# A change to a kernel

A Trainium2 kernel in raw Bass. Each change is traced through the code before it is run; then its result is given, and at the end why.

## The inputs

The reference program's inputs, by name, type and shape:

~~~text
L0_attn_X: float32 [1, 1024, 256]
L0_attn_ln_w: float32 [256]
L0_attn_ln_b: float32 [256]
L0_attn_W_in: float32 [256, 768]
L0_attn_W_out: float32 [256, 256]
L0_ffn_Wg: float32 [8, 256, 256]
L0_ffn_Wu: float32 [8, 256, 256]
L0_ffn_Wd: float32 [8, 256, 256]
L0_ffn_Ga: float32 [2, 256, 64]
L0_ffn_Gb: float32 [2, 64, 256]
L0_ffn_Ua: float32 [2, 256, 64]
L0_ffn_Ub: float32 [2, 64, 256]
L0_ffn_Da: float32 [2, 256, 64]
L0_ffn_Db: float32 [2, 64, 256]
L0_ffn_Wr: float32 [256, 8]
L0_ffn_temperature: float32 [1]
L1_attn_Wq: float32 [256, 2048]
L1_attn_Wk: float32 [256, 2048]
L1_attn_Wv: float32 [256, 2048]
L1_attn_Wb: float32 [256, 16]
L1_attn_bb: float32 [16]
L1_attn_Wg: float32 [256, 2048]
L1_attn_Wo: float32 [2048, 256]
L1_attn_qconv_w: float32 [2048, 4]
L1_attn_qconv_b: float32 [2048]
L1_attn_kconv_w: float32 [2048, 4]
L1_attn_kconv_b: float32 [2048]
L1_attn_qn_w: float32 [128]
L1_attn_qn_b: float32 [128]
L1_attn_kn_w: float32 [128]
L1_attn_kn_b: float32 [128]
L1_ffn_gate_weight: float32 [16, 256]
L1_ffn_gate_up_weights: float32 [16, 352, 256]
L1_ffn_down_weights: float32 [16, 256, 176]
L1_ffn_shared_gate_up: float32 [704, 256]
L1_ffn_shared_down: float32 [256, 352]
~~~

## The kernel

This version passes the check below. Parts that the changes do not touch are left out, as marked.

~~~python
import math
from contextlib import ExitStack
import numpy as np
import concourse.bass as bass
import concourse.mybir as mybir
F32 = mybir.dt.float32
F32R = mybir.dt.float32r
BF16 = mybir.dt.bfloat16
ALU = mybir.AluOpType
ACT = mybir.ActivationFunctionType
AX = mybir.AxisListType.X
P = 128
T = 1024
NT = T // P
D = 256
DK = D // P
HALF = 512
EPS = 1e-5
class Scope:
    def __init__(self, nc, tag):
        self.nc, self.tag, self.ctx, self.numbers = nc, tag, ExitStack(), []
    def __enter__(self):
        self.ctx.__enter__()
        return self
    def __exit__(self, *a):
        return self.ctx.__exit__(*a)
    def sb(self, name, shape, dt=F32):
        return self.ctx.enter_context(self.nc.sbuf_tensor(f"{self.tag}_{name}", shape, dt))
    def ps(self, name, shape, dt=F32):
        return self.ctx.enter_context(self.nc.psum_tensor(f"{self.tag}_{name}", shape, dt))
    def sem(self, name):
        handle = self.ctx.enter_context(self.nc.semaphore(f"{self.tag}_{name}"))
        self.numbers.append(handle.num)
        return handle
# ... lines 35 to 37 left out
def matmul3(pe, out, w, x, start, stop):
    pe.matmul(out, w[0], x[0], start=start, stop=False)
    pe.matmul(out, w[0], x[1], start=False, stop=False)
    return pe.matmul(out, w[1], x[0], start=False, stop=stop)
# ... lines 42 to 45 left out
NH, DH = 16, 16
ROT = DH // 2
TERMS = 3
QROWS = TERMS * DH
PB = 8
MROWS = 2
SLOTS = 8
VW = 32
CW = DH + 1
GROUP = 4
NGROUP = NH // GROUP
# ... lines 57 to 73 stand in the diff
        row_max = s.sb("row_max", [P, NT, 2])
# ... lines 75 to 77 left out
        probs = s.sb("probs", [P, PB, T])
        later = s.sb("later", [P, 4, HALF])
        ctx_T = [s.sb(f"ctx_T{b}", [P, HALF]) for b in range(2)]
        whole, inv = s.sb("whole", [P, 2, 4, 2, 2, CW]), s.sb("inv", [P, 2, 4, 2])
        ps_q = [s.ps(f"rows_q{b}", [P, HALF]) for b in range(3)]
        ps_k = [s.ps(f"rows_k{b}", [P, HALF]) for b in range(3)]
        ps_ctx = s.ps("ctx", [P, HALF])
        ps_turn = s.ps("turn", [P, HALF])
        turn_max_ps = ps_turn[0:MROWS * NT, 0:P]
        piece_ps = ps_turn[:, 0:HALF // 2]
        inner = probs[:, 0:2, :].rearrange("p a (c d) -> p (a c) d", d=D)
# ... lines 89 to 94 left out
        sem = s.sem
        const_zeroed, const_ready = sem("const_zeroed"), sem("const_ready")
# ... lines 97 to 107 left out
        pieced, piece_copied, prepared = (sem(n) for n in ("pieced", "piece_copied", "prepared"))
        swapped = [sem(f"swapped{half}") for half in range(2)]
        stacked = [sem(f"stacked{b}") for b in range(SLOTS)]
        scored_q, maxed, whole_ready = sem("scored_q"), sem("maxed"), sem("whole_ready")
        ones_ready, ones_stacked = sem("ones_ready"), sem("ones_stacked")
        max_split, max_turned, max_copied, max_stacked = (
# ... lines 114 to 119 stand in the diff
        K_LAG, W_LAG = 13, 2
        U_MAX, U_CTX, U_NORM, U_COPY = 2, 3, 7, 7
        FIRST_TURN = NT + U_MAX
        SLOTS_ALL = NH + 2
        PIECE_AT = {n: divmod(n, 2) for n in range(12)}
# ... lines 125 to 131 stand in the diff
                w = kk - W_LAG
                yield (g // NT, g % NT, g if g < UNITS else None, kk if 0 <= kk < UNITS else None,
                       w // 2 if w % 2 and 0 < w < UNITS else None)
        def plain_half(n):
            return temps[n][:, 0, :] if n < 2 else later[:, n - 2, :]
        def stack_block(eng, h, m, block):
            first, n = BLOCK_ROWS[block]
            at = m * SIDE + h % GROUP * DH
# ... lines 140 to 154 left out
        with nc.Block() as block:
            @block.sync
            def _(sp):
# ... lines 158 to 195 left out
                for h in range(NH):
                    sp.wait_ge(max_copied, h + 1)
                    for side in range(2):
                        at = side * SIDE_ROWS + QROWS
# ... lines 200 to 203 left out
                    if other < NH:
                        if other >= GROUP:
                            sp.wait_ge(prepared, 2 * (other // GROUP))
# ... lines 207 to 214 stand in the diff
                def power(j):
# ... lines 216 to 276 left out
                def weigh_ctx(h):
                    pool.wait_ge(inverted, h + 1)
# ... lines 279 to 293 stand in the diff
                swap_weights()
# ... lines 295 to 297 left out
                for h in range(NH):
# ... lines 299 to 301 left out
                    if h in PREPARED_AFTER:
# ... lines 303 to 308 stand in the diff
                    weigh_ctx(h)
            @block.tensor
            def _(pe):
                def turn_table(n, half):
                    if n == 0 and half == 0:
                        pe.wait_ge(const_ready, 1)
# ... lines 315 to 318 left out
                def turn_ln():
                    pe.wait_ge(ln_loaded, 32)
                    pe.transpose(ps_ln, ln_rows[:, :], ident[0:2 * DK, 0:2 * DK]).then_inc(ln_turned, 1)
# ... lines 322 to 411 left out
                def weigh(w):
# ... lines 413 to 416 left out
                    for odd in range(2):
                        for b in range(2):
                            j = 2 * b + odd
                            i = pe.matmul(ps_ctx[j * VW:(j + 1) * VW, :], v[:, 2 * p + odd, h, :],
# ... lines 421 to 426 stand in the diff
                turn_inner(0)
# ... lines 428 to 438 left out
                for n, u, g, kk, w in units():
# ... lines 440 to 450 left out
                    if n * NT + u in PIECE_AT:
# ... lines 452 to 457 stand in the diff
                def copy_table(n, half):
                    act.wait_ge(table_turned, 2 * n + half + 1)
                    act.activation(tables[:, n, half * HALF:(half + 1) * HALF], ps_table[n][half][:, :], ACT.Copy,
                                   scale=half_scale[:, 0:1]).then_inc(table_ready, 1)
                def copy_ln():
                    act.wait_ge(ln_turned, 1)
                    act.activation(inner_wb[:, :, :].rearrange("p n k -> p (n k)"), ps_ln, ACT.Copy).then_inc(ln_copied, 1)
# ... lines 465 to 551 left out
            def _(dve):
# ... lines 553 to 586 left out
                def row_maxima(g):
                    h, u = divmod(g, NT)
                    r, half = divmod(u, 2)
                    for side in range(2):
                        n, tile = 2 * g + side, r + side * NT // 2
                        dve.wait_ge(scored_q, n + 1)
                        dve.tensor_reduce(row_max[:, tile, half:half + 1], ps_q[n % 3][:, :], axis=AX, op=ALU.max)\
                            .then_inc(maxed, 1)
# ... lines 595 to 601 left out
                def norm_ctx(h):
                    dve.wait_ge(ctx_summed, h + 1)
# ... lines 604 to 609 stand in the diff
                dve.memset(v[:, :, :, DH:DH + 1].rearrange("p a b c -> p (a b) c"), 1.0).then_inc(v_ones, 1)
# ... lines 611 to 624 left out
                low(0)
                low(1)
# ... lines 627 to 634 stand in the diff
    JOBS = 4
    def __init__(self, s, tag, ident, neg_half, x, xn, x_parts, acc, turned, second_norm=True):
        self.ident, self.neg_half, self.x, self.xn, self.parts = ident, neg_half, x, xn, x_parts
        self.acc = [b[:, :].rearrange("p (c d) -> p c d", c=2) for b in acc]
        self.turned = [b[:, :].rearrange("p (k t) -> p k t", k=DK) for b in turned]
        names = ("first", "second") if second_norm else ("first",)
        self.stats = {m: s.sb(f"{tag}_stats_{m}", [P, NT, 6]) for m in names}
        self.mean_var = {m: s.sb(f"{tag}_mean_var_{m}", [P, NT, 2]) for m in names}
        self.var_eps = {m: s.sb(f"{tag}_var_eps_{m}", [P, NT]) for m in names}
        self.rstd = {m: s.sb(f"{tag}_rstd_{m}", [P, NT]) for m in names}
        self.shift = {m: s.sb(f"{tag}_shift_{m}", [P, NT]) for m in names}
        (self.first_var, self.second_var, self.first_rstd, self.second_rstd, self.taken, self.shifted, self.xn_ready,
         self.x_fixed, self.x_turned, self.high_done, self.low_done) = (s.sem(f"{tag}_{n}") for n in (
             "first_var", "second_var", "first_rstd", "second_rstd", "taken", "shifted", "xn_ready",
             "x_fixed", "x_turned", "high_done", "low_done"))
# ... lines 650 to 671 left out
            i = dve.scalar_tensor_tensor(self.x[:, t, :], self.acc[j][:, c, :], self.rstd["first"][:, t:t + 1],
                                         self.x[:, t, :], ALU.mult, ALU.add)
# ... lines 674 to 681 left out
        cols = slice(2 * j * P, (2 * j + 2) * P)
# ... lines 683 to 694 left out
    def act_norm(self, act, j):
        act.wait_ge(self.shifted, j + 1)
        for t in range(2 * j, 2 * j + 2):
            i = act.activation(self.xn[:, t, :], self.x[:, t, :], ACT.Identity, scale=self.rstd["second"][:, t:t + 1],
                               bias=self.shift["second"][:, t:t + 1])
        i.then_inc(self.xn_ready, 1)
# ... lines 701 to 704 left out
    def act_high(self, act, j):
        cols = slice(2 * j * P, (2 * j + 2) * P)
        act.wait_ge(self.x_turned, j + 1)
        act.activation(self.parts[0][:, :, cols], self.turned[j], ACT.Copy).then_inc(self.high_done, 1)
    def pe_turn(self, pe, j, free, count):
        pe.wait_ge(self.xn_ready, j + 1)
        pe.wait_ge(free, count)
        for c in range(2):
            for k in range(DK):
                i = pe.transpose(self.turned[j][:, k, c * P:(c + 1) * P], self.xn[:, 2 * j + c, k * P:(k + 1) * P],
                                 self.ident[:, :])
        i.then_inc(self.x_turned, 1)
NE = 8
FE = 256
FK = FE // P
NL, RANK = 2, 64
# ... lines 721 to 727 left out
RING = 3
PART_RING = 4
def stream_of(load):
    return None if load in (6, 7) else load - 2 * (load > 7)
# ... lines 732 to 745 left out
def over(nc, s, name, shape):
    with Scope(nc, f"{s.tag}_raw") as under:
        raw = under.sb(name, shape)
    return raw, s.sb(f"{name}_low", shape, F32R)
# ... lines 750 to 794 stand in the diff
        w_high, w_split = sem("w_high"), sem("w_split")
        gate_done, up_done, gate_free, up_free = sem("gate_done"), sem("up_done"), sem("gate_free"), sem("up_free")
# ... lines 797 to 802 left out
        down_high, down_split = sem("down_high"), sem("down_split")
        high_done, low_dve, low_pool, used = sem("high_done"), sem("low_dve"), sem("low_pool"), sem("used")
        jobs = [(m, e) for e in range(NL) for m in range(3)]
        tiles = [FK * e + f for _, e in VISITS for f in range(FK)]
        SRC = NE * FK
        on_dve = [i < SRC or i - SRC in (0, 1, 2, 3, 11, 13, 15) for i in range(2 * SRC)]
# ... lines 809 to 814 stand in the diff
        def load_expert(e, dst, done):
            for m, W in enumerate((Wg, Wu)):
                sp.dma_start(dst[:, m, :, :], W[e].rearrange("(k p) f -> p k f", p=P)).then_inc(done, 16)
        def stream(n, visits):
            sp.wait_ge(up_done, FK * visits)
            load_expert(STREAMED[n % 6], ring[n % RING][0], raw_loaded[n % RING])
        def load_row(v):
            half, e = VISITS[v]
            if v >= 4:
                sp.wait_ge(weighted, FK * (v - 3))
# ... lines 825 to 843 left out
        for h in range(2):
            sp.dma_start(w_dram[:, h * HALF:(h + 1) * HALF], w_rows[h]).then_inc(rows_stored, 16)
# ... lines 846 to 850 left out
                stream(n, n + 2)
# ... lines 852 to 875 stand in the diff
                for k in range(FK):
                    at = (FK * m + k) * P
                    i = pe.transpose(bank[at // HALF][:, at % HALF:at % HALF + P], a_sb[:, m, k, :], ident[:, :])
            i.then_inc(a_turned, 1)
        def multiply_low_rank(n):
            m, e = jobs[n]
# ... lines 882 to 888 stand in the diff
                i = pe.matmul(ps_product[n % 2][:, k, :], a_T[rows, m, k, :], b_sb[rows, m, :], start=True, stop=True)
            i.then_inc(producted, 1)
        def score():
# ... lines 892 to 894 left out
            for half in range(2):
                cols = slice(half * HALF, (half + 1) * HALF)
# ... lines 897 to 905 left out
        def turn_weights():
            pe.wait_ge(w_ready, 1)
            for c in range(NT):
                i = pe.transpose(rows_ps[c // 4][:, c % 4 * P:(c % 4 + 1) * P], w[:, c, :], ident[:, :])
            i.then_inc(w_turned, 1)
# ... lines 911 to 918 stand in the diff
            for m, ps, free, done in ((0, ps_gate, gate_free, gate_done), (1, ps_up, up_free, up_done)):
# ... lines 920 to 926 left out
        def combine(i):
            half, n = i // SRC, tiles[i]
            if on_dve[i]:
                pe.wait_ge(low_dve, sum(on_dve[:i + 1]))
            else:
                pe.wait_ge(low_pool, i + 1 - sum(on_dve[:i + 1]))
# ... lines 933 to 935 left out
            if i < SRC and i % 4 == 0:
                pe.wait_ge(down_split, i // 4 + 1)
# ... lines 938 to 967 stand in the diff
                turn_weights()
# ... lines 969 to 983 left out
    def act_program(act, linear):
        def split_high(load):
            n = stream_of(load)
            if n is None:
# ... lines 988 to 1001 stand in the diff
            act.activation(flat[:, 0:HALF], bank[0][:, :], ACT.Copy)
            act.activation(flat[:, HALF:768], bank[1][:, 0:768 - HALF], ACT.Copy).then_inc(a_copied, 1)
        def copy_product(n):
            act.wait_ge(producted, n + 1)
            act.activation(product[n][:, :, :], ps_product[n % 2], ACT.Copy).then_inc(evacuated, 1)
        def copy_rows(done, count, out):
            for h in range(2):
                act.wait_ge(done, count(h))
                act.activation(w_rows[h], rows_ps[h], ACT.Copy).then_inc(out, 1)
        def silu(u):
            if u >= 2:
                act.wait_ge(up_free, u - 1)
# ... lines 1014 to 1024 stand in the diff
            if i >= PART_RING:
# ... lines 1026 to 1051 stand in the diff
                act.wait_ge(z_ready, 1)
# ... lines 1053 to 1091 left out
        for j in (2, 3):
            tail1.act_high(act, j)
        for j in (2, 3):
# ... lines 1095 to 1109 stand in the diff
            dve.wait_ge(up_done, u + 1)
            if u == 6:
                dve.wait_ge(added, len(jobs))
# ... lines 1113 to 1122 stand in the diff
            dve.tensor_tensor(parts[i % PART_RING][1][:, :], mids[:, tiles[i], half * HALF:(half + 1) * HALF],
                              parts[i % PART_RING][0][:, :].bitcast(F32), ALU.subtract).then_inc(low_dve, 1)
# ... lines 1125 to 1132 left out
        def router():
# ... lines 1134 to 1167 left out
            dve.tensor_tensor(fb[:, :, :], fb[:, :, :], col(none[:, :], NE), ALU.mult)
            dve.drain()
# ... lines 1170 to 1179 stand in the diff
        tail0.dve_second(dve, 1)
# ... lines 1181 to 1236 left out
    def pool_program(pool, linear):
        def add_product(n):
# ... lines 1239 to 1245 left out
            pool.tensor_tensor(dst, dst, product[n][:, :, :], ALU.add).then_inc(added, 1)
        def weigh(u):
# ... lines 1248 to 1252 left out
            pool.tensor_tensor(out, out, weight[v % 4][:, :], ALU.mult).then_inc(weighted, 1)
        def source(i):
            half = i // SRC
            pool.wait_ge(high_done, i + 1)
# ... lines 1257 to 1265 stand in the diff
        tail0.pool_second(pool, 1)
# ... lines 1267 to 1289 left out
LH = 16
# ... lines 1291 to 1295 left out
        self.ident, self.neg_half, self.w, self.x_parts, self.x_tail = ident, neg_half, w, x_parts, x_tail
        self.decay_dram, self.norm_row, self.norm_col, self.gated_out = decay_dram, norm_row, norm_col, gated_out
        self.wq, self.wk, self.wv, self.taps, self.wb, self.bias, self.early_loaded = early
        sb, ps, sem = s.sb, s.ps, s.sem
        self.parts = {m: [sb(f"part_{m}{q}", [P, DK, n], F32R) for q in range(2)]
                      for m, n in (("q", HD), ("k", HD), ("v", 2 * HD), ("b", LH), ("gate", HD))}
# ... lines 1302 to 1308 left out
        self.normed = [sb(f"normed_{m}", [P, NT, HD]) for m in "qk"]
# ... lines 1310 to 1325 left out
        bank = [self.pair[2][:, h * HALF:(h + 1) * HALF].rearrange("p (n c h) -> p n c h", c=NT, h=LH) for h in range(2)]
# ... lines 1327 to 1358 left out
        rows = self.decay_dram[n].rearrange("(h c) t -> h (c t)", h=LH)
# ... lines 1360 to 1390 left out
        for dram, rows in zip(self.decay_dram, self.sum_rows):
# ... lines 1392 to 1408 left out
        cols = slice(half * HALF, (half + 1) * HALF)
# ... lines 1410 to 1857 left out
        pool.affine_select(out=self.upto, in_=self.upto, compare_op=ALU.is_ge, fill=0.0, base=0,
                           pattern=[[1, P]], channel_multiplier=-1).then_inc(self.upto_ready, 1)
# ... lines 1860 to 1912 left out
RT = NX * FX // P
ST = -(-FS // P)
TILES = [RT + n for n in range(ST)] + list(range(RT))
NTILE = len(TILES)
TILE_ROWS = [min(P, FS - n * P) for n in range(ST)] + [P] * RT
W_RING, LOAD_RING, ROW_RING = 4, 2, 2
# ... lines 1919 to 1924 left out
            dve.scalar_tensor_tensor(self.x[:, t, :], self.acc[j][:, c, :], self.rstd["first"][:, t:t + 1],
                                     self.x[:, t, :], ALU.mult, ALU.add)
# ... lines 1927 to 1931 left out
    def __init__(self, s, ident, gate_weight, earlier, x_parts, w_dram, space, scratch, banks, gw_ps):
        self.ident, self.gate_weight, self.earlier, self.x_parts, self.w_dram = ident, gate_weight, earlier, x_parts, w_dram
        self.greater, self.same, self.w_rows = scratch
        self.gw, self.order = space
        self.gw_parts = [s.sb(f"gw_part{q}", [P, DK, NX], F32R) for q in range(2)]
        self.w = s.sb("w", [P, NT, NX])
        self.mask = s.sb("mask", [P, NT, NX])
        self.total = s.sb("total", [P, NT])
        self.gw_ps = gw_ps.rearrange("p (k n) -> p k n", k=DK)
        self.rows_ps = [b[0:NX, :] for b in banks]
        self.logits = banks[0][:, 0:NT * NX].rearrange("p (c n) -> p c n", c=NT)
        (self.loaded, self.gw_turned, self.gw_copied, self.rows_scored, self.rows_copied, self.scored, self.shifted,
         self.exped, self.w_ready, self.turned, self.rows_ready, self.stored) = (s.sem(name) for name in (
             "r_loaded", "gw_turned", "gw_copied", "rows_scored", "rows_copied", "scored", "shifted",
             "exped", "w_ready", "turned", "rows_ready", "stored"))
# ... lines 1947 to 1961 left out
        for half in range(2):
# ... lines 1963 to 1978 left out
        for half in range(2):
# ... lines 1980 to 1998 left out
        before = self.order[:, :, :].rearrange("p (o i) j -> p o i j", o=1).to_broadcast(shape)
# ... lines 2000 to 2025 left out
        at = (n - RT) * P
        k = min(P, FS - at)
        gu = shared_gu.rearrange("(m f) d -> m f d", m=2)
        for m, what in enumerate(("gate", "up")):
# ... lines 2030 to 2034 left out
    for e, r, k, rows in expert_pieces(n):
        for m, what in enumerate(("gate", "up")):
# ... lines 2037 to 2039 left out
    at = n * P
# ... lines 2041 to 2045 left out
def late_block(nc, ident, neg_half, x, x_parts, gated, w_o, space, router_sources, w_dram, weights, store):
    w_o_raw, w_o_low, w_o_loaded = w_o
    with Scope(nc, "late") as s:
# ... lines 2049 to 2063 left out
        xn = mids[:, RT - 2:RT, :].rearrange("p a (c d) -> p (a c) d", d=D)
        scratch = [mids[:, b:b + 2, :].rearrange("p a (c i j) -> p (a c) i j", i=NX, j=NX) for b in (RT - 7, RT - 5)]
        scratch.append(mids[0:NX, RT - 3, :])
        bank = [s.ps(f"bank{n}", [P, HALF]) for n in range(8)]
# ... lines 2068 to 2071 left out
        gate_weight, earlier = router_sources
        router = TopRouter(s, ident, gate_weight, earlier, x_parts, w_dram, (gw, order.rearrange("p (a b) -> p a b", a=NX)),
                           scratch, bank[4:6], bank[7][:, 0:DK * NX])
        sem = s.sem
        o_high, o_split = sem("o_high"), sem("o_split")
        out_high, out_low_dve, out_low_pool, out_used = (sem(f"out_{n}") for n in ("high", "low_dve", "low_pool", "used"))
        sum_high, sum_low_dve, sum_low_pool, sum_used = (sem(f"sum_{n}") for n in ("high", "low_dve", "low_pool", "used"))
        loaded = [sem(f"loaded{b}") for b in range(LOAD_RING)]
        row_loaded = [sem(f"row_loaded{b}") for b in range(ROW_RING)]
        w_turned, d_turned, w_high, d_high, w_split, d_split = (
            sem(n) for n in ("w_turned", "d_turned", "w_high", "d_high", "w_split", "d_split"))
        gate_done, up_done, gate_taken, up_taken, weighted, stored = (
            sem(n) for n in ("gate_done", "up_done", "gate_taken", "up_taken", "weighted", "y_stored"))
        PASSES = ((0, 4), (4, 2), (6, 2))
# ... lines 2086 to 2511 left out
def network(nc, a, rope_table, earlier_table, out):
# ... lines 2513 to 2521 left out
    with Scope(nc, "net") as net:
        ident = net.sb("ident", [P, P])
        neg_half = net.sb("neg_half", [P, 2 * NT])
# ... lines 2525 to 2531 stand in the diff
            lin_wv_both = early.sb("lin_w_v", [P, 2, DK, 2 * HD])
# ... lines 2533 to 2535 left out
            lin_loaded = early.sem("lin_loaded")
# ... lines 2537 to 2553 left out
            with Scope(nc, "s0") as s:
                xn = s.sb("xn", [P, NT, D])
                w_outs, golden_loaded = over(nc, s, "w_out", [P, DK, D]), s.sem("golden_loaded")
# ... lines 2557 to 2579 stand in the diff
            with Scope(nc, "s2") as s:
                gated = s.sb("gated", [P, LH, T])
                w_o, w_o_loaded = over(nc, s, "w_o", [P, LH, D]), early.sem("w_o_loaded")
                w = {m: a[f"L1_attn_W{n}"] for m, n in (("q", "q"), ("k", "k"), ("v", "v"), ("gate", "g"))}
                with Scope(nc, "lin") as lin:
                    linear = LinearAttention(lin, ident=ident, neg_half=neg_half, w=w, x_parts=x_parts, x_tail=golden.tail,
                                             decay_dram=decay_sums, norm_row=norm_row, norm_col=norm_col, gated_out=gated,
                                             early=(lin_wq, lin_wk, lin_wv, lin_taps, lin_wb, lin_bias, lin_loaded))
# ... lines 2588 to 2621 left out
~~~

## The check

Each version is built for the chip and then run in the instruction-level simulator with its race detector on. The run must end, and the outputs must be finite and agree with the reference within bounds. A version can fail by a data race, a semaphore race, a deadlock, NaN or inf, wrong values, a read of memory that it has not written, or a refusal by the build. The simulator fills memory that was never written with NaN and refuses most reads of bytes that still belong to an earlier tile.

## Change 1, to the kernel above

~~~diff
--- before.py
+++ after.py
@@ -57,17 +57,23 @@
 SIDE = GROUP * DH
 BLOCK_ROWS = ((0, 2 * DH), (2 * DH, DH))
 SIDE_ROWS = P // 2
-def attention_block(nc, x, xn, context, ident, identb, neg_half, xT, tables, temps, sources, prefetch):
+class GoldenFirst:
+    def __init__(self, ring, w_out, w_out_loaded, raw_loaded, parts):
+        self.ring, self.w_out, self.w_out_loaded, self.raw_loaded = ring, w_out, w_out_loaded, raw_loaded
+        self.high = [parts[0][:, b, :].rearrange("p (m k f) -> p m k f", m=2, k=DK) for b in range(2)]
+        self.ctx_parts = [parts[1][:, n, :] for n in range(2)]
+def attention_block(nc, x, xn, context, ident, neg_half, xT, tables, parts, w_v, sources, golden, golden_sources):
     x_tiles, ln_w, ln_b, w_in, rope_table = sources
+    w_v, w_out_high = w_v
+    temps = [golden.ring[b][0][:, :, :, :].rearrange("p m k f -> p m (k f)") for b in range(2)]
+    load_w_out, load_ring = golden_sources
     with Scope(nc, "attn") as s:
         ln_rows, inner_wb = s.sb("ln_rows", [2 * DK, P]), s.sb("inner_wb", [P, 2, DK])
         rope = s.sb("rope", [P, NT, 2, ROT // 2])
         half_scale = s.sb("half_scale", [P, 1])
         w_qk, w_swap = s.sb("w_qk", [P, DK, NGROUP, 2 * SIDE]), s.sb("w_swap", [P, DK, 2 * SIDE])
-        w_v = s.sb("w_v", [P, DK, D])
         stats, mean_var = s.sb("stats", [P, NT, 6]), s.sb("mean_var", [P, NT, 2])
         var, rstd, shift = s.sb("var", [P, NT, 2]), s.sb("rstd", [P, NT, 2]), s.sb("shift", [P, NT])
-        parts = [s.sb(f"part{b}", [P, 2, T], F32R) for b in range(2)]
         v = s.sb("v", [P, NT, NH, VW])
         q_stack, k_stack = s.sb("q_stack", [P, SLOTS, HALF], F32R), s.sb("k_stack", [P, SLOTS, T], F32R)
         minus_ones = s.sb("minus_ones", [MROWS, T], F32R)
@@ -114,6 +120,8 @@
             sem(n) for n in ("max_split", "max_turned", "max_copied", "max_stacked"))
         scored_k, exped = sem("scored_k"), sem("exped")
         summed, ctx_copied = sem("summed"), sem("ctx_copied")
+        early_turned, early_high, early_split, ring_high, w_out_split = (
+            sem(n) for n in ("early_turned", "early_high", "early_split", "ring_high", "w_out_split"))
         ctx_turned, ctx_taken, ctx_summed, inverted, normed = (
             sem(n) for n in ("ctx_turned", "ctx_taken", "ctx_summed", "inverted", "normed"))
         UNITS = NT * NH
@@ -125,7 +133,9 @@
         SWAPPED_AFTER = {1: 2, 2: 3, 6: 4, 7: 5}
         PREPARED_AFTER = {0: 0, 1: 1, 2: 2, 3: 3, 7: 4, 8: 5}
         FIRST_STACKED = 3
-        PREFETCH_AFTER = 14
+        W_OUT_AFTER, RING_AFTER = 10, 13
+        EARLY_AT = {UNITS + 1: ("turn", 0), UNITS + 2: ("rows", 0), UNITS + 3: ("rows", 1),
+                    UNITS + 4: ("project", 0), UNITS + 5: ("project", 1), UNITS + 7: ("turn", 1)}
         def units():
             for g in range(SLOTS_ALL * NT):
                 kk = g - K_LAG
@@ -207,8 +217,11 @@
                         stack_head(other)
                     if h in SWAPPED_AFTER:
                         swap(SWAPPED_AFTER[h])
-                    if h == PREFETCH_AFTER:
-                        prefetch(sp)
+                    if h == W_OUT_AFTER:
+                        load_w_out(sp)
+                    if h == RING_AFTER:
+                        sp.wait_ge(prepared, 6)
+                        load_ring(sp)
             @block.gpsimd
             def _(pool):
                 one = dict(scalar1=1.0, scalar2=0.0, op0=ALU.mult, op1=ALU.add)
@@ -279,15 +292,19 @@
                     out = context[:, :, h * DH:(h + 1) * DH].rearrange("p (b c) d -> p c b d", b=2)
                     weights = inv[:, h % 2, :, :].rearrange("p c (b o) -> p c b o", o=1).to_broadcast((P, 4, 2, DH))
                     pool.tensor_tensor(out, whole[:, h % 2, :, :, 0, 0:DH], weights, ALU.mult).then_inc(normed, 1)
+                def split_w_out():
+                    w_out, w_out_low = golden.w_out
+                    pool.wait_ge(golden.w_out_loaded, 16)
+                    pool.tensor_scalar(w_out_high[:, :, :], w_out[:, :, :], **one)
+                    pool.drain()
+                    pool.tensor_tensor(w_out_low[:, :, :], w_out[:, :, :], w_out_high[:, :, :].bitcast(F32), ALU.subtract)\
+                        .then_inc(w_out_split, 1)
                 pool.memset(ident[:, :], 0.0)
-                pool.memset(identb[:, :], 0.0)
                 pool.memset(neg_half[:, :], -0.5).then_inc(const_zeroed, 1)
                 pool.wait_ge(const_zeroed, 1)
                 pool.drain()
-                for m in (ident, identb):
-                    i = pool.affine_select(out=m[:, :], in_=m[:, :], compare_op=ALU.not_equal, fill=1.0,
-                                           base=0, pattern=[[-1, P]], channel_multiplier=1)
-                i.then_inc(const_ready, 1)
+                pool.affine_select(out=ident[:, :], in_=ident[:, :], compare_op=ALU.not_equal, fill=1.0,
+                                   base=0, pattern=[[-1, P]], channel_multiplier=1).then_inc(const_ready, 1)
                 rope_tables()
                 power(0)
                 power(1)
@@ -303,6 +320,8 @@
                         prepare(PREPARED_AFTER[h])
                     if h >= 2:
                         add_ctx(h - 2)
+                    if h == NH - 2:
+                        split_w_out()
                 weigh_ctx(NH - 3)
                 for h in (NH - 2, NH - 1):
                     add_ctx(h)
@@ -421,6 +440,26 @@
                                           probs[:, (2 * w + odd) % PB, b * HALF:(b + 1) * HALF],
                                           start=(p == 0), stop=(p == NT // 2 - 1))
                     i.then_inc(summed, 1)
+                def turn_early(half):
+                    if half == 0:
+                        pe.wait_ge(maxed, 2 * UNITS)
+                        pe.wait_ge(normed, NH // 2)
+                    else:
+                        pe.wait_ge(early_split, 1)
+                    for c in range(4):
+                        i = pe.transpose(ps_q[2][:, c * P:(c + 1) * P], context[:, 4 * half + c, 0:P], ident[:, :])
+                    i.then_inc(early_turned, 1)
+                def add_rows(j):
+                    for c in range(2):
+                        pe.matmul(ps_q[j][:, c * D:(c + 1) * D], ident[:, :], xn[:, 2 * j + c, :], start=(c == 0), stop=False)
+                def project_early(j):
+                    if j == 0:
+                        pe.wait_ge(early_split, 1)
+                        pe.wait_ge(w_out_split, 1)
+                    for c in range(2):
+                        rows = slice((2 * j + c) * P, (2 * j + c + 1) * P)
+                        matmul3(pe, ps_q[j][:, c * D:(c + 1) * D], [q[:, rows] for q in golden.ctx_parts],
+                                [q[:, 0, :] for q in (w_out_high, golden.w_out[1])], False, False)
                 turn_table(0, 0)
                 turn_table(0, 1)
                 turn_ln()
@@ -452,6 +491,9 @@
                         project_piece(*PIECE_AT[n * NT + u])
                     if w is not None:
                         weigh(w)
+                    if n * NT + u in EARLY_AT:
+                        what, j = EARLY_AT[n * NT + u]
+                        {"turn": turn_early, "rows": add_rows, "project": project_early}[what](j)
                 turn_ctx(NH - 1)
             @block.scalar
             def _(act):
@@ -604,6 +646,20 @@
                     if h >= 2:
                         dve.wait_ge(normed, h - 1)
                     dve.reciprocal(inv[:, h % 2, :, :], whole[:, h % 2, :, :, 0, DH]).then_inc(inverted, 1)
+                def split_ring(b):
+                    raw, low = (q[:, :, :, :] for q in golden.ring[b])
+                    high = golden.high[b]
+                    dve.wait_ge(golden.raw_loaded[b], 32)
+                    dve.tensor_copy(high, raw).then_inc(ring_high, 1)
+                    dve.wait_ge(ring_high, b + 1)
+                    dve.tensor_tensor(low, raw, high.bitcast(F32), ALU.subtract)
+                def split_early(half):
+                    cols = slice(half * HALF, (half + 1) * HALF)
+                    high, low = (q[:, cols] for q in golden.ctx_parts)
+                    dve.wait_ge(early_turned, half + 1)
+                    dve.tensor_copy(high, ps_q[2][:, :]).then_inc(early_high, 1)
+                    dve.wait_ge(early_high, half + 1)
+                    dve.tensor_tensor(low, ps_q[2][:, :], high.bitcast(F32), ALU.subtract).then_inc(early_split, 1)
                 dve.memset(minus_ones[:, :].bitcast(F32), -1.0).then_inc(ones_ready, 1)
                 dve.memset(v[:, :, :, DH:VW].rearrange("p a b c -> p (a b) c"), 0.0)
                 dve.drain()
@@ -627,8 +683,14 @@
                 for n, u, g, kk, w in units():
                     if g is not None:
                         row_maxima(g)
-                    if u == U_NORM and 3 <= n:
+                    if u == U_NORM and 3 <= n < NH:
                         norm_ctx(n - 3)
+                split_early(0)
+                split_ring(0)
+                norm_ctx(NH - 3)
+                split_early(1)
+                split_ring(1)
+                norm_ctx(NH - 2)
                 norm_ctx(NH - 1)
     return s.numbers
 class Tail:
@@ -750,45 +812,44 @@
 class Programs:
     def __init__(self, sp, pe, act, dve, pool, tail, numbers):
         self.sp, self.pe, self.act, self.dve, self.pool, self.tail, self.numbers = sp, pe, act, dve, pool, tail, numbers
-def golden_programs(nc, ident, neg_half, x, xn, context, x_parts, w_outs, experts_raw, weights, lora, earlier, w_dram, prefetch, used_numbers):
+def golden_programs(nc, ident, neg_half, x, xn, context, x_parts, first, w_out_high, w_down_high_last, experts_raw, weights, lora, earlier, w_dram, prefetch, used_numbers):
     Wg, Wu, Wd, Wr, temperature = weights
     ring, fixed, raw_loaded = experts_raw
-    w_out, w_out_low = w_outs
+    high, ctx_early, w_out_low = first.high, first.ctx_parts, first.w_out[1]
     with Scope(nc, "gold") as s:
         w_down, w_down_low = over(nc, s, "w_down", [P, NE * FK, D])
-        w_down_high = s.sb("w_down_high", [P, NE * FK, D], F32R)
+        w_down_high_first = s.sb("w_down_high", [P, NE * FK // 2, D], F32R)
         gated = [xn[:, 2 * b:2 * b + 2, :].rearrange("p c d -> p (c d)") for b in range(2)]
         weight = [s.sb(f"weight{b}", [P, HALF]) for b in range(4)]
-        high = [s.sb(f"high{b}", [P, 2, DK, FE], F32R) for b in range(2)]
         wr = s.sb("wr", [P, DK, NE])
         wr_parts = [s.sb(f"wr_part{q}", [P, DK, NE], F32R) for q in range(2)]
         temp, inv_temp = s.sb("temp", [P, 1]), s.sb("inv_temp", [P, 1])
         order = s.sb("order", [P, NE, NE])
         z, ez, dist, w, fb, zone, mask = (s.sb(n, [P, NT, NE]) for n in ("z", "ez", "dist", "w", "fb", "zone", "mask"))
         total, none = s.sb("total", [P, NT]), s.sb("none", [P, NT])
-        with Scope(nc, "gold_first") as first:
-            ctx_high, ctx_low = (first.sb(f"ctx_{n}", [P, DK, T], F32R) for n in ("high", "low"))
-            first.sb("between", [P, 6, T])
-            a_sb, a_T = first.sb("a", [P, 3, FK, P]), first.sb("a_T", [P, 3, FK, P])
-            b_sb = first.sb("b", [P, 3, FE])
-            product = [first.sb(f"product_sb{b}", [P, FK, FE]) for b in range(6)]
+        with Scope(nc, "gold_first") as under:
+            ctx_late = [under.sb(f"ctx_{n}", [P, T], F32R) for n in ("high", "low")]
+            under.sb("between", [P, 8, T])
+            a_sb, a_T = under.sb("a", [P, 3, FK, P]), under.sb("a_T", [P, 3, FK, P])
+            b_sb = under.sb("b", [P, 3, FE])
+            product = [under.sb(f"product_sb{b}", [P, FK, FE]) for b in range(6)]
         mids = s.sb("mids", [P, NE * FK, T])
         with Scope(nc, "gold_second") as second:
-            w_out_high = second.sb("w_out_high", [P, DK, D], F32R)
             greater, same = (second.sb(n, [P, NT, NE, NE]) for n in ("greater", "same"))
         parts = [[s.sb(f"part{m}{b}", [P, HALF], F32R) for m in range(2)] for b in range(PART_RING)]
-        bank = [s.ps(f"bank{n}", [P, HALF]) for n in range(8)]
+        banks = [s.ps(f"bank{n}", [P, HALF]) for n in range(8)]
+        bank = banks[4:8] + banks[0:4]
         w_rows = [weight[2 + h][0:NE, :] for h in range(2)]
         tail0 = Tail(s, "tail0", ident, neg_half, x, context, x_parts, bank[4:8], bank[0:4])
-        tail1 = Tail(s, "tail1", ident, neg_half, x, context, x_parts, [bank[n] for n in (6, 2, 7, 3)],
-                     [bank[n] for n in (0, 4, 1, 5)])
+        tail1 = Tail(s, "tail1", ident, neg_half, x, context, x_parts, [banks[n] for n in (6, 2, 7, 3)],
+                     [banks[n] for n in (0, 4, 1, 5)])
         ps_gate, ps_up = [bank[4], bank[0]], [bank[5], bank[1]]
         ps_product = [bank[n][:, :].rearrange("p (k f) -> p k f", k=FK) for n in (2, 3)]
         rows_ps = [bank[n][0:NE, :] for n in (6, 7)]
         logits = bank[2][:, 0:NT * NE].rearrange("p (c n) -> p c n", c=NT)
         sem = s.sem
         ctx_turned, ctx_high_done, ctx_low_done = sem("ctx_turned"), sem("ctx_high_done"), sem("ctx_low_done")
-        w_out_split, summed0 = sem("w_out_split"), sem("summed0")
+        summed0 = sem("summed0")
         a_loaded, a_turned, a_copied = sem("a_loaded"), sem("a_turned"), sem("a_copied")
         producted, evacuated, added = sem("producted"), sem("evacuated"), sem("added")
         fixed_loaded, down_loaded = sem("fixed_loaded"), sem("down_loaded")
@@ -809,6 +870,12 @@
         CHUNKS = (1, 2, 3, 0)
         def raw_of(load):
             return fixed[load - 6][0] if load in (6, 7) else ring[stream_of(load) % RING][0]
+        def down_chunk(n):
+            c = slice(4 * CHUNKS[n], 4 * CHUNKS[n] + 4)
+            at = 4 * (CHUNKS[n] % 2)
+            return w_down[:, c, :], (w_down_high_first, w_down_high_last)[CHUNKS[n] // 2][:, at:at + 4, :], w_down_low[:, c, :]
+        def down_tile(n):
+            return (w_down_high_first, w_down_high_last)[n // 8][:, n % 8, :], w_down_low[:, n, :]
         def low_of(load):
             return fixed[load - 6][1] if load in (6, 7) else ring[stream_of(load) % RING][1]
     def sp_program(sp):
@@ -852,24 +919,21 @@
         prefetch(sp)
     def pe_program(pe, linear):
         def turn_context(h):
-            for k in range(DK):
-                for c in range(4):
-                    i = pe.transpose(bank[2 * h + k][:, c * P:(c + 1) * P], context[:, 4 * h + c, k * P:(k + 1) * P],
-                                     ident[:, :])
-                i.then_inc(ctx_turned, 1)
+            for c in range(4):
+                i = pe.transpose(bank[2 * h + 1][:, c * P:(c + 1) * P], context[:, 4 * h + c, P:2 * P], ident[:, :])
+            i.then_inc(ctx_turned, 1)
         def add_residual(j):
             for c in range(2):
                 pe.matmul(tail0.acc[j][:, c, :], ident[:, :], xn[:, 2 * j + c, :], start=(c == 0), stop=False)
-        def project_context(j):
-            pe.wait_ge(ctx_low_done, 2 * (j // 2) + 2)
-            if j == 0:
-                pe.wait_ge(w_out_split, 1)
+        def project_context(j, k):
+            if k == 1:
+                pe.wait_ge(ctx_low_done, j // 2 + 1)
             for c in range(2):
                 rows = slice((2 * j + c) * P, (2 * j + c + 1) * P)
-                for k in range(DK):
-                    i = matmul3(pe, tail0.acc[j][:, c, :], [q[:, k, rows] for q in (ctx_high, ctx_low)],
-                                [q[:, k, :] for q in (w_out_high, w_out_low)], False, c == 1 and k == DK - 1)
-            i.then_inc(summed0, 1)
+                i = matmul3(pe, tail0.acc[j][:, c, :], [q[:, rows] for q in (ctx_early, ctx_late)[k]],
+                            [q[:, k, :] for q in (w_out_high, w_out_low)], False, k == 1 and c == 1)
+            if k == 1:
+                i.then_inc(summed0, 1)
         def turn_low_rank():
             pe.wait_ge(a_loaded, 16 * 4 * len(lora))
             for m in range(3):
@@ -882,7 +946,7 @@
             rows = slice(e * RANK, (e + 1) * RANK)
             if n == 0:
                 pe.wait_ge(a_copied, 1)
-                pe.wait_ge(ctx_low_done, 4)
+                pe.wait_ge(ctx_low_done, 2)
             if n >= 2:
                 pe.wait_ge(evacuated, n - 1)
             for k in range(FK):
@@ -911,8 +975,8 @@
         def unit(v, f):
             half, load, u = VISITS[v][0], LOAD_OF_VISIT[v], FK * v + f
             cols = slice(half * HALF, (half + 1) * HALF)
-            if f == 0:
-                pe.wait_ge(w_split, load + 1)
+            if f == 0 and load >= 2:
+                pe.wait_ge(w_split, load - 1)
             if u == 0:
                 pe.wait_ge(tail0.low_done, 2)
                 pe.wait_ge(tail0.taken, 2)
@@ -938,30 +1002,31 @@
             for c in range(4):
                 j = 2 * half + c // 2
                 o = matmul3(pe, tail1.acc[j][:, c % 2, :], [q[:, c * P:(c + 1) * P] for q in parts[i % PART_RING]],
-                            [q[:, n, :] for q in (w_down_high, w_down_low)],
+                            down_tile(n),
                             i % SRC == 0 and c % 2 == 0, i % SRC == SRC - 1 and c % 2 == 1)
             o.then_inc(used, 1)
         turn_context(0)
         turn_context(1)
-        add_residual(0)
-        add_residual(1)
-        project_context(0)
-        project_context(1)
-        turn_low_rank()
+        project_context(0, 1)
+        project_context(1, 1)
         add_residual(2)
         add_residual(3)
+        project_context(2, 0)
+        project_context(3, 0)
+        project_context(2, 1)
+        project_context(3, 1)
+        turn_low_rank()
         multiply_low_rank(0)
         multiply_low_rank(1)
-        project_context(2)
-        project_context(3)
         tail0.pe_turn(pe, 0, a_copied, 1)
         multiply_low_rank(2)
+        tail0.pe_turn(pe, 1, a_copied, 1)
         multiply_low_rank(3)
-        tail0.pe_turn(pe, 1, a_copied, 1)
-        multiply_low_rank(4)
-        multiply_low_rank(5)
         for v in range(len(VISITS)):
             unit(v, 0)
+            if v == 0:
+                multiply_low_rank(4)
+                multiply_low_rank(5)
             if v == 2:
                 turn_scores()
             if v == 7:
@@ -988,14 +1053,11 @@
                 act.wait_ge(added, 3 * (load - 6) + 2)
             else:
                 act.wait_ge(raw_loaded[n % RING], 32 * (n // RING + 1))
-            if load >= 2:
-                act.wait_ge(up_done, FK * ((load if load < 8 else load + 2) - 1))
+            act.wait_ge(up_done, FK * ((load if load < 8 else load + 2) - 1))
             act.activation(high[load % 2][:, :, :, :], raw_of(load)[:, :, :, :], ACT.Copy).then_inc(w_high, 1)
         def context_high(h):
-            for k in range(DK):
-                act.wait_ge(ctx_turned, 2 * h + k + 1)
-                act.activation(ctx_high[:, k, h * HALF:(h + 1) * HALF], bank[2 * h + k][:, :], ACT.Copy)\
-                    .then_inc(ctx_high_done, 1)
+            act.wait_ge(ctx_turned, h + 1)
+            act.activation(ctx_late[0][:, h * HALF:(h + 1) * HALF], bank[2 * h + 1][:, :], ACT.Copy).then_inc(ctx_high_done, 1)
         def copy_low_rank():
             act.wait_ge(a_turned, 1)
             flat = a_T[:, :, :, :].rearrange("p m k t -> p (m k t)")
@@ -1014,11 +1076,11 @@
             act.wait_ge(gate_done, u + 1)
             act.activation(gated[u % 2], ps_gate[u % 2][:, :], ACT.Silu).then_inc(gate_free, 1)
         def down_part(n):
-            c = slice(4 * CHUNKS[n], 4 * CHUNKS[n] + 4)
+            raw, high_part, _ = down_chunk(n)
             if n == 0:
                 act.wait_ge(down_loaded, 16)
                 act.wait_ge(added, len(jobs))
-            act.activation(w_down_high[:, c, :], w_down[:, c, :], ACT.Copy).then_inc(down_high, 1)
+            act.activation(high_part, raw, ACT.Copy).then_inc(down_high, 1)
         def source(i):
             half = i // SRC
             act.wait_ge(weighted, i + 1)
@@ -1026,26 +1088,26 @@
                 act.wait_ge(used, i - PART_RING + 1)
             act.activation(parts[i % PART_RING][0][:, :], mids[:, tiles[i], half * HALF:(half + 1) * HALF], ACT.Copy)\
                 .then_inc(high_done, 1)
-        split_high(0)
         context_high(0)
         context_high(1)
-        split_high(1)
         copy_low_rank()
+        tail0.act_norm(act, 0)
         copy_product(0)
+        tail0.act_norm(act, 1)
+        tail0.act_high(act, 0)
         copy_product(1)
-        tail0.act_norm(act, 0)
-        tail0.act_high(act, 0)
+        tail0.act_high(act, 1)
         copy_product(2)
-        tail0.act_norm(act, 1)
-        tail0.act_high(act, 1)
-        for n in range(3, len(jobs)):
-            copy_product(n)
+        copy_product(3)
         tail0.act_fix(act, 0)
         tail0.act_fix(act, 1)
         for v in range(len(VISITS)):
             if 1 <= v and v + 1 < len(VISITS) and LOAD_OF_VISIT[v + 1] > max(LOAD_OF_VISIT[:v + 1]):
                 split_high(LOAD_OF_VISIT[v + 1])
             silu(2 * v)
+            if v == 0:
+                copy_product(4)
+                copy_product(5)
             if v == 0:
                 tail0.act_norm(act, 2)
             if v == 3:
@@ -1095,15 +1157,14 @@
             tail1.act_fix(act, j)
     def dve_program(dve, linear):
         def split_low(load):
-            dve.wait_ge(w_high, load + 1)
+            dve.wait_ge(w_high, load - 1)
             dve.tensor_tensor(low_of(load)[:, :, :, :], raw_of(load)[:, :, :, :], high[load % 2][:, :, :, :].bitcast(F32),
                               ALU.subtract).then_inc(w_split, 1)
         def context_low(h):
             cols = slice(h * HALF, (h + 1) * HALF)
-            for k in range(DK):
-                dve.wait_ge(ctx_high_done, 2 * h + k + 1)
-                dve.tensor_tensor(ctx_low[:, k, cols], bank[2 * h + k][:, :], ctx_high[:, k, cols].bitcast(F32),
-                                  ALU.subtract).then_inc(ctx_low_done, 1)
+            dve.wait_ge(ctx_high_done, h + 1)
+            dve.tensor_tensor(ctx_late[1][:, cols], bank[2 * h + 1][:, :], ctx_late[0][:, cols].bitcast(F32), ALU.subtract)\
+                .then_inc(ctx_low_done, 1)
         def hidden(u):
             half = VISITS[u // FK][0]
             dve.wait_ge(gate_free, u + 1)
@@ -1113,10 +1174,9 @@
             dve.tensor_tensor(mids[:, tiles[u], half * HALF:(half + 1) * HALF], gated[u % 2], ps_up[u % 2][:, :],
                               ALU.mult).then_inc(up_free, 1)
         def down_part(n):
-            c = slice(4 * CHUNKS[n], 4 * CHUNKS[n] + 4)
+            raw, high_part, low_part = down_chunk(n)
             dve.wait_ge(down_high, n + 1)
-            dve.tensor_tensor(w_down_low[:, c, :], w_down[:, c, :], w_down_high[:, c, :].bitcast(F32),
-                              ALU.subtract).then_inc(down_split, 1)
+            dve.tensor_tensor(low_part, raw, high_part.bitcast(F32), ALU.subtract).then_inc(down_split, 1)
         def source(i):
             half = i // SRC
             dve.wait_ge(high_done, i + 1)
@@ -1170,10 +1230,8 @@
             yield dve.tensor_tensor(w[:, :, :], w[:, :, :], fb[:, :, :], ALU.add)
             dve.drain()
             yield normalise(w[:, :, :]).then_inc(w_ready, 1)
-        split_low(0)
         context_low(0)
         context_low(1)
-        split_low(1)
         tail0.dve_first(dve, 0, summed0, 1)
         tail0.dve_first(dve, 1, summed0, 2)
         tail0.dve_second(dve, 0)
@@ -1257,9 +1315,6 @@
             pool.tensor_tensor(parts[i % PART_RING][1][:, :], mids[:, tiles[i], half * HALF:(half + 1) * HALF],
                                parts[i % PART_RING][0][:, :].bitcast(F32), ALU.subtract).then_inc(low_pool, 1)
         pool.sem_clear(range(min(used_numbers), max(used_numbers) + 1))
-        pool.tensor_scalar(w_out_high[:, :, :], w_out[:, :, :], 1.0, 0.0, ALU.mult, ALU.add)
-        pool.drain()
-        pool.tensor_tensor(w_out_low[:, :, :], w_out[:, :, :], w_out_high[:, :, :].bitcast(F32), ALU.subtract).then_inc(w_out_split, 1)
         tail0.pool_first(pool, 0)
         tail0.pool_first(pool, 1)
         tail0.pool_second(pool, 0)
@@ -2525,7 +2580,6 @@
         x = net.sb("x", [P, NT, D])
         x_parts_raw, x_parts = zip(*(over(nc, net, f"x_part{m}", [P, DK, T]) for m in range(2)))
         with Scope(nc, "early") as early:
-            identb = early.sb("identb", [P, P], BF16)
             norm_row = early.sb("norm_row", [P, 2, HD])
             norm_col = early.sb("norm_col", [P, 4])
             lin_wq, lin_wk = ([early.sb(f"lin_w_{m}{b}", [P, DK, HD]) for b in range(2)] for m in "qk")
@@ -2557,23 +2611,24 @@
                 ring = [over(nc, s, f"ring{b}", [P, 2, DK, FE]) for b in range(RING - 1)]
                 raw_loaded = [s.sem(f"raw_loaded{b}") for b in range(RING)]
                 context = s.sb("context", [P, NT, D])
-                def prefetch_golden(sp):
+                parts = [s.sb(f"part{b}", [P, 2, T], F32R) for b in range(2)]
+                w_v = over(nc, s, "w_v", [P, DK, D])
+                first = GoldenFirst(ring, w_outs, golden_loaded, raw_loaded, parts)
+                def load_w_out(sp):
                     sp.dma_start(w_outs[0][:, :, :], by_tiles(a["L0_attn_W_out"])).then_inc(golden_loaded, 16)
+                def load_ring(sp):
                     for b in range(RING - 1):
                         for m, W in enumerate((a["L0_ffn_Wg"], a["L0_ffn_Wu"])):
                             sp.dma_start(ring[b][0][:, m, :, :], by_tiles(W[STREAMED[b]])).then_inc(raw_loaded[b], 16)
-                    sp.wait_ge(golden_loaded, 16)
-                    for b in range(RING - 1):
-                        sp.wait_ge(raw_loaded[b], 32)
                 attention_numbers = attention_block(
-                    nc, x, xn, context, ident, identb, neg_half, xT=x_parts_raw[0], tables=x_parts_raw[1],
-                    temps=[r[0][:, :, :, :].rearrange("p m k f -> p m (k f)") for r in ring],
+                    nc, x, xn, context, ident, neg_half, xT=x_parts_raw[0], tables=x_parts_raw[1], parts=parts, w_v=w_v,
                     sources=(by_tiles(a["L0_attn_X"][0]), a["L0_attn_ln_w"].rearrange("(k p) -> k p", p=P),
                              a["L0_attn_ln_b"].rearrange("(k p) -> k p", p=P), by_tiles(a["L0_attn_W_in"]), rope_table),
-                    prefetch=prefetch_golden)
+                    golden=first, golden_sources=(load_w_out, load_ring))
                 ring.append(over(nc, s, "ring2", [P, 2, DK, FE]))
                 fixed = [over(nc, s, f"fixed{e}", [P, 2, DK, FE]) for e in range(NL)]
-                golden = golden_programs(nc, ident, neg_half, x, xn, context, x_parts, w_outs, (ring, fixed, raw_loaded),
+                golden = golden_programs(nc, ident, neg_half, x, xn, context, x_parts, first, w_v[1],
+                             parts[1][:, :, :].rearrange("p m (a d) -> p (m a) d", d=D), (ring, fixed, raw_loaded),
                              [a[f"L0_ffn_{n}"] for n in ("Wg", "Wu", "Wd", "Wr", "temperature")],
                              [(a[f"L0_ffn_{m}a"], a[f"L0_ffn_{m}b"]) for m in "GUD"], earlier_table, gold_w, prefetch_linear,
                              attention_numbers)
~~~

### Trace

1. Hunks, in order.
- `GoldenFirst`: `high[b]` = `parts[0][:, b, :]`, `ctx_parts[n]` = `parts[1][:, n, :]`; `parts` and `w_v` leave the attention scope.
- Five new semaphores, `W_OUT_AFTER` 10, `RING_AFTER` 13, `EARLY_AT` slots 129 to 135.
- SP: two loads replace the prefetch.
- Pool: `split_w_out` at h = 14; `identb` goes.
- PE: `turn_early` into `ps_q[2]`; `add_rows`, `project_early` into `ps_q[0]`, `ps_q[1]`.
- DVE: `split_ring`, `split_early`; `norm_ctx` 13 and 14 move.
- Golden: `w_down_high` halved, `ctx_late`, `bank` rotated by 4, `down_chunk`, `down_tile`.
- Golden PE, ACT, DVE, Pool: k = 0 work (but for `project_context(2, 0)` and `(3, 0)`) and splits 0, 1 removed, waits recounted, order changed.
- `network`: `parts` and `over(..., "w_v")` in `s0`; SP's closing waits removed.

2. Removed waits. SP waited on `golden_loaded` 16 and `raw_loaded[b]` 32. Pool now waits `w_out_loaded, 16` and DVE `raw_loaded[b], 32` (two DMAs of 16) before the first reads. `load_ring` overwrites `temps`; `sp.wait_ge(prepared, 6)` covers the six entries of `PREPARED_AFTER`.

3. Does the attention tail deadlock? UNITS = 128, g runs to 143. Head h's last `weigh` is at g = 8h + 22; with `U_CTX` = 3 and the final `turn_ctx(NH - 1)`, head h turns in slot h + 3: head 12 at g = 123, 13 at 131, 14 at 139. The loop lines that place this are left out.
- g = 129: `maxed` 256 comes from `row_maxima(127)`, which precedes `norm_ctx(12)`; `normed` 8 came earlier.
- g = 132: `early_split` 1 needs DVE past `norm_ctx(12)`, hence `add_ctx(12)` at Pool h = 14, hence g = 123. `w_out_split` follows that call and needs the load at SP h = 10.
- `split_ring(0)` needs `max_copied` 14, from slot 14.
- `norm_ctx(13)` needs g = 131; `split_early(1)` needs g = 135, which waits only `early_split` 1.
Every wait points to an earlier PE slot.

4. PSUM in the tail. `maxed` 256 means every `tensor_reduce` has left all three `ps_q` banks before g = 129, 130, 131 write them. `turn_early(1)` overwrites `ps_q[2]` after `early_split` 1, raised by its last reader. Columns `0:P` of `context` are heads 0 to 7, matching `normed` 8. In `add_rows`, c = 0 starts and clears the bank's bits, c = 1 overwrites columns 256:512, and `project_early` adds. Who last writes `xn` is left out.

5. Do the new writes into `parts` hit the stack DMAs? `split_early(0)` and `split_ring(0)` follow `row_maxima(127)`, which waited `scored_q` 256; head 15's scores need its stacked rows. The `stacked` wait itself is left out. DVE's read of its own `high` is held by `early_high` 1, 2 and `ring_high` 1, 2. Shapes: 1024 = 2·2·256 per `high[b]`. All outputs are 4-byte SBUF, and each instruction takes at most one PSUM input.

6. `w_out_high` lies over raw `w_v`. Pool writes it after `add_ctx(12)`, which depends on head 12's context and so on the matmuls that read `w_v`. It is written whole under its own name before `project_early` reads it, behind `w_out_split` 1. `pool.drain()` separates the high write from its read.

7. The group carried across blocks. `tail0.acc` = `bank[4:8]` = `banks[0:4]`. Both scopes allocate eight full banks, with `rows_q0`, `rows_q1` first in one and `bank0`, `bank1` first in the other. `project_context(0, 1)` and `(1, 1)` add with start False onto the early sums. Is the state kept? The Trainium skill, page "PSUM — Partial Sum Buffer", states that the written-bits belong to physical PSUM and are shared by tensors aliasing a bank, and that a start clears only its own bank. Between the two halves, starts land on attention banks 2 to 7 and on `bank[1]`, `bank[3]` = `banks[5]`, `banks[7]`. The first engine read of `acc[0]` follows `summed0` 1, after both column halves were written under the new name. Whether the simulator counts the accumulation itself as a read under the new name, the Trainium skill does not say; this stays open as a risk.

8. Golden counts. `ctx_turned`, `ctx_high_done`, `ctx_low_done` now reach 2; waits are h + 1 and j // 2 + 1 = 1, 1, 2, 2. `summed0` rises in order j = 0, 1, 2, 3. The first `split_high` is load 2, giving `w_high` 1 = load − 1, and `w_split` likewise. It overwrites `high[0]` after `up_done` 2. `turn_low_rank` writes `bank[0]`, `bank[1]` after PE's wait on `ctx_low_done` 2 in `project_context(2, 1)`, which frees `bank[1]`.

9. Golden order, ACT against PE. `copy_low_rank` needs `a_turned`; `act_norm(0)` needs DVE work behind `summed0` 1, 2. `act_high(0)` needs `pe_turn(0)`, waiting `xn_ready` 1, already given. `multiply_low_rank(2)` waits `evacuated` 1, and `copy_product(0)` precedes `act_high(0)`. `multiply_low_rank(3)` waits 2, 4 waits 3, 5 waits 4; copies 2 and 3 stand before `silu(0)`. No cycle appears. `tail0.turned[2:4]` share banks with `ps_product`; those `pe_turn` calls and their waits are left out.

10. Rotation against `tail1`. It keeps `banks` 6, 2, 7, 3. `logits` and `ps_product[0]` are now `banks[6]`, `rows_ps[0]` is `banks[2]`: the pairs {6, 2} and {7, 3} hold the same tenants, swapped. `combine(0)` waits a low part that follows `weighted` 1, hence the router's reads. The turned banks 0, 4, 1, 5 are still the gate and up banks, finished before the combines complete.

11. `w_down_high_last` is `parts[1]` as [128, 8, 256]. Chunk 1 goes to first[4:8], 2 to last[0:4], 3 to last[4:8], 0 to first[0:4]; `down_tile(9)` reads last[1], row 9. ACT's first `down_part` waits `added` 6, downstream of matmuls issued after `project_context(3, 0)`, the last reader of `ctx_early`. The Trainium skill, page "TensorE: Matmul & The Clock Gate", states that matmuls start and end in program order, which closes the overwrite.

12. Overlays and space. Under `mids`, 2·4 + 32 = 40 KiB equals the former 16 + 24, so `a`, `a_T`, `b`, `product` keep their offsets. `greater` now lies under the first golden part, written after `weighted` 1. Golden grows by 18 − 16 KiB less 256 bytes; the total cannot be formed. No printed line still uses `identb`.

13. Weighing. No printed line gives a certain fault. The possible ones, by likelihood: a refusal of the carried accumulation in step 7, then the unsignalled last writes of `split_ring` and `project_early`, then space. The riskiest new access is `project_context(0, 1)` adding onto `ps_q[0]`'s sum; it is closed by `bank = banks[4:8] + banks[0:4]`, which keeps every start off those two banks. The forecast is a pass.

Verdict before the run: it passes the check (chance of passing: 57 in 100).

### Result

The version read memory that it had not written, or went out of bounds.

~~~text
RuntimeError: Attempt to read data for psum tensor gold_bank0 (id: 9) accessed memory that's potentially conflicting with
  - attn_rows_q0 (line 30, 
~~~

## Trying a fix

Step 7 left this open: `project_context(0, 1)` adds with start False through `gold_bank0` (id 9, the tensor read), while the bytes still belong to `attn_rows_q0` (line 30; message cut there). `bank1` has the same slip. Both halves need one tensor per bank, hence allocation in `s0`.

~~~diff
--- before.py
+++ after.py
@@ -86,5 +86,5 @@
         ctx_T = [s.sb(f"ctx_T{b}", [P, HALF]) for b in range(2)]
         whole, inv = s.sb("whole", [P, 2, 4, 2, 2, CW]), s.sb("inv", [P, 2, 4, 2])
-        ps_q = [s.ps(f"rows_q{b}", [P, HALF]) for b in range(3)]
+        ps_q = golden.sums + [s.ps("rows_q2", [P, HALF])]
         ps_k = [s.ps(f"rows_k{b}", [P, HALF]) for b in range(3)]
         ps_ctx = s.ps("ctx", [P, HALF])
@@ -838,5 +838,5 @@
             greater, same = (second.sb(n, [P, NT, NE, NE]) for n in ("greater", "same"))
         parts = [[s.sb(f"part{m}{b}", [P, HALF], F32R) for m in range(2)] for b in range(PART_RING)]
-        banks = [s.ps(f"bank{n}", [P, HALF]) for n in range(8)]
+        banks = first.sums + [s.ps(f"bank{n}", [P, HALF]) for n in range(2, 8)]
         bank = banks[4:8] + banks[0:4]
         w_rows = [weight[2 + h][0:NE, :] for h in range(2)]
@@ -2615,4 +2615,5 @@
                 w_v = over(nc, s, "w_v", [P, DK, D])
                 first = GoldenFirst(ring, w_outs, golden_loaded, raw_loaded, parts)
+                first.sums = [s.ps(f"sum{b}", [P, HALF]) for b in range(2)]
                 def load_w_out(sp):
                     sp.dma_start(w_outs[0][:, :, :], by_tiles(a["L0_attn_W_out"])).then_inc(golden_loaded, 16)
~~~

The early and late matmuls now name the same two tensors, so the carried sums are no longer read under a new owner. Each scope adds six banks to the two shared ones: eight, in the former order, with SBUF and semaphores unchanged. Left-out bank uses and a later fault hidden by this stop, such as the unsignalled writes of `split_ring` across the block end, remain the risk; a pass is likelier. Chance of passing: 80 in 100.

The patched version passed the check.

The pass confirms that `sum0` and `sum1`, named in both blocks, end the refusal. By the printed allocations they likely occupy the same two banks as before, so the instructions do the same (the patched version was not run on a chip): the patch settles ownership for the check and drops the reliance on matching allocation order. Nothing of the change is given up. The `bank1` half was not tested alone.

## Why change 1 failed

The check decides the case: it refuses most reads, under a new name, of bytes that still belong to an earlier tensor, and this accumulation is among them. Before the change, `add_residual(0)` and `add_residual(1)` wrote their accumulators with `start=(c == 0)` inside the golden block. By the Trainium skill, page "PSUM — Partial Sum Buffer", tensors aliasing a bank share the written-bits, so by the printed lines only the checker objects.

The trace in hindsight. Step 7 reached the fault and left it open as a risk. It tested whether the written-bits survive, which concerns the chip, and took comfort in "after both column halves were written under the new name". Those writes all have start `False`, so they need the old bytes.

The printed code shows the two owners: `s.ps(f"rows_q{b}", ...)` in scope `attn` and `s.ps(f"bank{n}", ...)` in scope `gold`. The check's stated refusal then applies.

Step 13 ranked this risk first, yet called the access "closed by `bank = banks[4:8] + banks[0:4]`". That line keeps starts off the two banks, and it is also what places `acc[0]` on `banks[0]`. It changes no ownership; in the patched version the shared tensors do.

To carry over. When a change carries a PSUM accumulation from one allocation scope into the next, check that both halves use the same tensor handle. A matmul without start, as the first access to a newly allocated tensor, depends, where the written-bits are set, on bytes that still belong to the earlier one.
